# A change to a kernel

A Trainium2 kernel in raw Bass. Each change is traced through the code before it is run; then its result is given, and at the end why.

## The inputs

The reference program's inputs, by name, type and shape:

~~~text
L0_attn_X: float32 [1, 1024, 256]
L0_attn_ln_w: float32 [256]
L0_attn_ln_b: float32 [256]
L0_attn_W_in: float32 [256, 768]
L0_attn_W_out: float32 [256, 256]
L0_ffn_Wg: float32 [8, 256, 256]
L0_ffn_Wu: float32 [8, 256, 256]
L0_ffn_Wd: float32 [8, 256, 256]
L0_ffn_Ga: float32 [2, 256, 64]
L0_ffn_Gb: float32 [2, 64, 256]
L0_ffn_Ua: float32 [2, 256, 64]
L0_ffn_Ub: float32 [2, 64, 256]
L0_ffn_Da: float32 [2, 256, 64]
L0_ffn_Db: float32 [2, 64, 256]
L0_ffn_Wr: float32 [256, 8]
L0_ffn_temperature: float32 [1]
L1_attn_Wq: float32 [256, 2048]
L1_attn_Wk: float32 [256, 2048]
L1_attn_Wv: float32 [256, 2048]
L1_attn_Wb: float32 [256, 16]
L1_attn_bb: float32 [16]
L1_attn_Wg: float32 [256, 2048]
L1_attn_Wo: float32 [2048, 256]
L1_attn_qconv_w: float32 [2048, 4]
L1_attn_qconv_b: float32 [2048]
L1_attn_kconv_w: float32 [2048, 4]
L1_attn_kconv_b: float32 [2048]
L1_attn_qn_w: float32 [128]
L1_attn_qn_b: float32 [128]
L1_attn_kn_w: float32 [128]
L1_attn_kn_b: float32 [128]
L1_ffn_gate_weight: float32 [16, 256]
L1_ffn_gate_up_weights: float32 [16, 352, 256]
L1_ffn_down_weights: float32 [16, 256, 176]
L1_ffn_shared_gate_up: float32 [704, 256]
L1_ffn_shared_down: float32 [256, 352]
~~~

## The kernel

This version passes the check below. Parts that the changes do not touch are left out, as marked.

~~~python
import math
from contextlib import ExitStack
import numpy as np
import concourse.bass as bass
import concourse.mybir as mybir
F32 = mybir.dt.float32
F32R = mybir.dt.float32r
BF16 = mybir.dt.bfloat16
ALU = mybir.AluOpType
ACT = mybir.ActivationFunctionType
AX = mybir.AxisListType.X
P = 128
T = 1024
# ... lines 14 to 16 left out
HALF = 512
# ... lines 18 to 30 left out
    def sem(self, name):
        handle = self.ctx.enter_context(self.nc.semaphore(f"{self.tag}_{name}"))
        self.numbers.append(handle.num)
        return handle
# ... lines 35 to 45 left out
FE = 256
FK = FE // P
# ... lines 48 to 63 left out
class GoldenFirst:
    def __init__(self, ring, w_out, w_out_loaded, raw_loaded, parts, sums, later, a_loaded):
# ... lines 66 to 68 left out
        self.a = flat[:, 0:3 * FK * P].rearrange("p (m k t) -> p m k t", m=3, k=FK)
        self.b = flat[:, 3 * FK * P:6 * FK * P].rearrange("p (m f) -> p m f", m=3)
# ... lines 71 to 73 left out
def attention_block(nc, x, xn, context, ident, neg_half, xT, tables, parts, w_v, sources, golden, golden_sources):
# ... lines 75 to 78 left out
    with Scope(nc, "attn") as s:
# ... lines 80 to 108 left out
        sem = s.sem
# ... lines 110 to 227 left out
        with nc.Block() as block:
# ... lines 229 to 381 left out
            def _(pe):
# ... lines 383 to 484 left out
                def weigh(w, odd):
                    h, r = divmod(w, ROUNDS)
                    t = 2 * r + odd
                    pe.wait_ge(exped, 4 * w + 3 + odd)
                    if t == 0 and h >= 1:
                        pe.wait_ge(ctx_copied, h)
                    for j in range(4):
                        i = pe.matmul(sums[j * VW:(j + 1) * VW, :], v[:, t, h, :],
                                      probs[:, (2 * w + odd) % PB, j * QUARTER:(j + 1) * QUARTER],
                                      start=(t == 0), stop=(t == NT - 1))
                    i.then_inc(summed, 1)
# ... lines 496 to 530 left out
                for n, q, k, w in rounds():
# ... lines 532 to 542 left out
                    if w is not None:
                        weigh(w, 0)
# ... lines 545 to 551 left out
                    if w is not None:
                        weigh(w, 1)
# ... lines 554 to 678 left out
            def _(dve):
                def variance(j):
                    dve.wait_ge(x_loaded[j], 16)
                    tiles = slice(2 * j, 2 * j + 2)
# ... lines 683 to 688 left out
                    dve.tensor_scalar(var[:, tiles, 0], mean_var[:, tiles, 1], EPS, None, ALU.add)
                    dve.tensor_scalar(var[:, tiles, 1], mean_var[:, tiles, 1], 1.0 + EPS, EPS * EPS, ALU.mult, ALU.add)\
# ... lines 691 to 776 left out
class Tail:
    JOBS = 4
    def __init__(self, s, tag, ident, neg_half, x, xn, x_parts, acc, turned, second_norm=True):
# ... lines 780 to 788 left out
        (self.first_var, self.second_var, self.first_rstd, self.second_rstd, self.taken, self.shifted, self.xn_ready,
         self.x_fixed, self.x_turned, self.high_done, self.low_done) = (s.sem(f"{tag}_{n}") for n in (
             "first_var", "second_var", "first_rstd", "second_rstd", "taken", "shifted", "xn_ready",
             "x_fixed", "x_turned", "high_done", "low_done"))
# ... lines 793 to 808 left out
    def dve_second(self, dve, j, x_free=None):
        dve.wait_ge(self.first_rstd, j + 1)
        if x_free is not None:
            dve.wait_ge(x_free, j + 1)
        for c in range(2):
            t = 2 * j + c
            i = dve.scalar_tensor_tensor(self.x[:, t, :], self.acc[j][:, c, :], self.rstd["first"][:, t:t + 1],
                                         self.x[:, t, :], ALU.mult, ALU.add)
        i.then_inc(self.taken, 1)
        self.minus_mean(dve, j, "first")
        dve.drain()
        self.variance(dve, j, "second", lambda c: self.x[:, 2 * j + c, :]).then_inc(self.second_var, 1)
# ... lines 821 to 831 left out
    def pool_first(self, pool, j):
        pool.wait_ge(self.first_var, j + 1)
        self.power(pool, j, "first").then_inc(self.first_rstd, 1)
# ... lines 835 to 843 left out
    def act_fix(self, act, j):
        for t in range(2 * j, 2 * j + 2):
            i = act.activation(self.x[:, t, :], self.x[:, t, :], ACT.Identity, bias=self.shift["first"][:, t:t + 1])
        i.then_inc(self.x_fixed, 1)
# ... lines 848 to 859 left out
NE = 8
# ... lines 861 to 864 left out
VISITS = [(0, e) for e in (2, 3, 4, 5, 6, 7, 0, 1)] + [(1, e) for e in range(NE)]
# ... lines 866 to 868 left out
PART_RING = 4
# ... lines 870 to 891 left out
        self.sp, self.pe, self.act, self.dve, self.pool, self.tail, self.numbers = sp, pe, act, dve, pool, tail, numbers
def golden_programs(nc, ident, neg_half, x, xn, context, x_parts, first, w_out_high, w_down_high_last, experts_raw, weights, earlier, w_dram, prefetch, used_numbers):
# ... lines 894 to 896 left out
    with Scope(nc, "gold") as s:
        w_down, w_down_low = over(nc, s, "w_down", [P, NE * FK, D])
        w_down_high_first = s.sb("w_down_high", [P, NE * FK // 2, D], F32R)
        gated = [xn[:, 2 * b:2 * b + 2, :].rearrange("p c d -> p (c d)") for b in range(2)]
        weight = [first.later[:, b, :] for b in range(4)]
# ... lines 902 to 907 left out
        with Scope(nc, "gold_first") as under:
            ctx_late = [under.sb(f"ctx_{n}", [P, T], F32R) for n in ("high", "low")]
            under.sb("between", [P, 8, T])
            a_T = under.sb("a_T", [P, 3, FK, P])
            product = [under.sb(f"product_sb{b}", [P, FK, FE]) for b in range(6)]
        mids = s.sb("mids", [P, NE * FK, T])
        with Scope(nc, "gold_second") as second:
            greater, same = (second.sb(n, [P, NT, NE, NE]) for n in ("greater", "same"))
        parts = [[s.sb(f"part{m}{b}", [P, HALF], F32R) for m in range(2)] for b in range(PART_RING)]
        a_sb, b_sb, a_loaded = first.a, first.b, first.a_loaded
        banks = first.sums + [s.ps(f"bank{n}", [P, HALF]) for n in range(2, 8)]
        bank = banks[4:8] + banks[0:4]
        w_rows = [first.later[0:NE, 2 + h, :] for h in range(2)]
        tail0 = Tail(s, "tail0", ident, neg_half, x, context, x_parts, bank[4:8], bank[0:4])
        tail1 = Tail(s, "tail1", ident, neg_half, x, context, x_parts, [banks[n] for n in (6, 2, 7, 3)],
                     [banks[n] for n in (0, 4, 1, 5)])
        ps_gate, ps_up = [bank[4], bank[0]], [bank[5], bank[1]]
        ps_product = [bank[n][:, :].rearrange("p (k f) -> p k f", k=FK) for n in (2, 3)]
        rows_ps = [bank[n][0:NE, :] for n in (6, 7)]
        logits = bank[2][:, 0:NT * NE].rearrange("p (c n) -> p c n", c=NT)
        sem = s.sem
        ctx_turned, ctx_high_done, ctx_low_done = sem("ctx_turned"), sem("ctx_high_done"), sem("ctx_low_done")
        summed0 = sem("summed0")
        a_turned, a_copied = sem("a_turned"), sem("a_copied")
        producted, evacuated, added = sem("producted"), sem("evacuated"), sem("added")
        fixed_loaded, down_loaded = sem("fixed_loaded"), sem("down_loaded")
# ... lines 934 to 939 stand in the diff
            sem(n) for n in ("scored", "z_ready", "e_ready", "d_ready", "f_ready", "w_ready"))
        w_turned, rows_ready, rows_stored = sem("w_turned"), sem("rows_ready"), sem("rows_stored")
        down_high, down_split = sem("down_high"), sem("down_split")
        high_done, low_dve, low_pool, used = sem("high_done"), sem("low_dve"), sem("low_pool"), sem("used")
# ... lines 944 to 950 stand in the diff
        def down_chunk(n):
            c = slice(4 * CHUNKS[n], 4 * CHUNKS[n] + 4)
            at = 4 * (CHUNKS[n] % 2)
            return w_down[:, c, :], (w_down_high_first, w_down_high_last)[CHUNKS[n] // 2][:, at:at + 4, :], w_down_low[:, c, :]
        def down_tile(n):
            return (w_down_high_first, w_down_high_last)[n // 8][:, n % 8, :], w_down_low[:, n, :]
        def low_of(load):
            return fixed[load - 6][1] if load in (6, 7) else ring[stream_of(load) % RING][1]
    def sp_program(sp):
        def load_expert(e, dst, done):
            for m, W in enumerate((Wg, Wu)):
                sp.dma_start(dst[:, m, :, :], W[e].rearrange("(k p) f -> p k f", p=P)).then_inc(done, 16)
        def stream(n, visits):
            sp.wait_ge(up_done, FK * visits)
            load_expert(STREAMED[n % 6], ring[n % RING][0], raw_loaded[n % RING])
# ... lines 966 to 972 stand in the diff
        sp.dma_start(temp[:, :], temperature.rearrange("(o n) -> o n", o=1).to_broadcast((P, 1))).then_inc(r_loaded, 16)
        sp.dma_start(order[:, :, :], earlier[0:NE, 0:NE].rearrange("(o a) b -> o a b", o=1).to_broadcast((P, NE, NE)))\
            .then_inc(r_loaded, 16)
        load_expert(STREAMED[2], ring[2][0], raw_loaded[2])
        for e in range(NL):
            load_expert(e, fixed[e][0], fixed_loaded)
        sp.dma_start(w_down[:, :, :].rearrange("p (e k) d -> p e k d", e=NE),
                     Wd.rearrange("e (k p) d -> p e k d", p=P)).then_inc(down_loaded, 16)
        for n in range(3, 9):
            stream(n, n - 2)
        sp.wait_ge(rows_ready, 2)
        for h in range(2):
            sp.dma_start(w_dram[:, h * HALF:(h + 1) * HALF], w_rows[h]).then_inc(rows_stored, 16)
        sp.wait_ge(rows_stored, 32)
        for v in range(len(VISITS)):
            load_row(v)
            if v in (3, 4, 6):
                n = {3: 9, 4: 10, 6: 11}[v]
                stream(n, n + 2)
        prefetch(sp)
    def pe_program(pe, linear):
        def turn_context(h):
# ... lines 995 to 1009 left out
        def turn_low_rank():
            pe.wait_ge(a_loaded, 16 * 2 * NL * 3)
            for m in range(3):
                for k in range(FK):
                    at = (FK * m + k) * P
                    i = pe.transpose(bank[at // HALF * 2][:, at % HALF:at % HALF + P], a_sb[:, m, k, :], ident[:, :])
            i.then_inc(a_turned, 1)
        def multiply_low_rank(n):
# ... lines 1018 to 1024 left out
            for k in range(FK):
# ... lines 1026 to 1047 left out
        def unit(v, f):
            half, load, u = VISITS[v][0], LOAD_OF_VISIT[v], FK * v + f
# ... lines 1050 to 1055 left out
            for m, ps, free, done in ((0, ps_gate, gate_free, gate_done), (1, ps_up, up_free, up_done)):
# ... lines 1057 to 1063 left out
        def combine(i):
            half, n = i // SRC, tiles[i]
            if on_dve[i]:
                pe.wait_ge(low_dve, sum(on_dve[:i + 1]))
            else:
                pe.wait_ge(low_pool, i + 1 - sum(on_dve[:i + 1]))
# ... lines 1070 to 1072 left out
            if i < SRC and i % 4 == 0:
                pe.wait_ge(down_split, i // 4 + 1)
            for c in range(4):
                j = 2 * half + c // 2
                o = matmul3(pe, tail1.acc[j][:, c % 2, :], [q[:, c * P:(c + 1) * P] for q in parts[i % PART_RING]],
                            down_tile(n),
                            i % SRC == 0 and c % 2 == 0, i % SRC == SRC - 1 and c % 2 == 1)
# ... lines 1080 to 1084 left out
        project_context(1, 1)
        for n in range(len(jobs)):
            multiply_low_rank(n)
        add_residual(2)
        add_residual(3)
        project_context(2, 0)
        tail0.pe_turn(pe, 0, a_copied, 1)
        project_context(3, 0)
        tail0.pe_turn(pe, 1, a_copied, 1)
        project_context(2, 1)
        project_context(3, 1)
        for v in range(len(VISITS)):
            unit(v, 0)
            if v == 2:
                turn_scores()
            if v == 7:
                turn_weights()
            if v == 1:
                tail0.pe_turn(pe, 2, evacuated, 5)
                tail0.pe_turn(pe, 3, evacuated, 6)
            unit(v, 1)
            if v == 1:
# ... lines 1107 to 1115 stand in the diff
        tail1.pe_turn(pe, 3, up_free, 2 * SRC)
    def act_program(act, linear):
        def split_high(load):
            n = stream_of(load)
            if n is None:
                act.wait_ge(added, 3 * (load - 6) + 2)
            else:
                act.wait_ge(raw_loaded[n % RING], 32 * (n // RING + 1))
            act.wait_ge(up_done, FK * ((load if load < 8 else load + 2) - 1))
            act.activation(high[load % 2][:, :, :, :], raw_of(load)[:, :, :, :], ACT.Copy).then_inc(w_high, 1)
        def context_high(h):
            act.wait_ge(ctx_turned, h + 1)
            act.activation(ctx_late[0][:, h * HALF:(h + 1) * HALF], bank[2 * h + 1][:, :], ACT.Copy).then_inc(ctx_high_done, 1)
        def copy_low_rank():
            act.wait_ge(a_turned, 1)
            flat = a_T[:, :, :, :].rearrange("p m k t -> p (m k t)")
            act.activation(flat[:, 0:HALF], bank[0][:, :], ACT.Copy)
            act.activation(flat[:, HALF:768], bank[2][:, 0:768 - HALF], ACT.Copy).then_inc(a_copied, 1)
        def copy_product(n):
            act.wait_ge(producted, n + 1)
            act.activation(product[n][:, :, :], ps_product[n % 2], ACT.Copy).then_inc(evacuated, 1)
        def copy_rows(done, count, out):
            for h in range(2):
                act.wait_ge(done, count(h))
                act.activation(w_rows[h], rows_ps[h], ACT.Copy).then_inc(out, 1)
        def silu(u):
            if u >= 2:
                act.wait_ge(up_free, u - 1)
            act.wait_ge(gate_done, u + 1)
            act.activation(gated[u % 2], ps_gate[u % 2][:, :], ACT.Silu).then_inc(gate_free, 1)
        def down_part(n):
            raw, high_part, _ = down_chunk(n)
            if n == 0:
                act.wait_ge(down_loaded, 16)
                act.wait_ge(added, len(jobs))
# ... lines 1151 to 1157 stand in the diff
                .then_inc(high_done, 1)
        context_high(0)
        context_high(1)
        copy_low_rank()
        for n in range(len(jobs)):
            copy_product(n)
        tail0.act_norm(act, 0)
        tail0.act_norm(act, 1)
        tail0.act_high(act, 0)
        tail0.act_high(act, 1)
        tail0.act_fix(act, 0)
        tail0.act_fix(act, 1)
        for v in range(len(VISITS)):
            if 1 <= v and v + 1 < len(VISITS) and LOAD_OF_VISIT[v + 1] > max(LOAD_OF_VISIT[:v + 1]):
                split_high(LOAD_OF_VISIT[v + 1])
            silu(2 * v)
            if v == 0:
                tail0.act_norm(act, 2)
            if v == 3:
                act.wait_ge(z_ready, 1)
                act.activation(ez[:, :, :], z[:, :, :], ACT.Exp, scale=-1.0).then_inc(e_ready, 1)
            if v == 4:
                act.wait_ge(d_ready, 1)
                act.activation(w[:, :, :], dist[:, :, :], ACT.Exp, scale=-1.0 / 0.1)
                act.activation(fb[:, :, :], dist[:, :, :], ACT.Exp, scale=-1.0 / 0.3).then_inc(f_ready, 1)
            if v == 15:
                source(0)
                source(1)
                source(2)
                source(3)
            silu(2 * v + 1)
            if v == 0:
                tail0.act_norm(act, 3)
                tail0.act_high(act, 2)
                tail0.act_high(act, 3)
            if v == 1:
                copy_rows(rows_scored, lambda h: h + 1, rows_copied)
                tail0.act_fix(act, 2)
                tail0.act_fix(act, 3)
            if v == 7:
                copy_rows(w_turned, lambda h: 1, rows_ready)
            if 8 <= v < 12:
# ... lines 1200 to 1216 stand in the diff
        for j in (2, 3):
            tail1.act_high(act, j)
        for j in (2, 3):
            tail1.act_fix(act, j)
    def dve_program(dve, linear):
        def split_low(load):
            dve.wait_ge(w_high, load - 1)
            dve.tensor_tensor(low_of(load)[:, :, :, :], raw_of(load)[:, :, :, :], high[load % 2][:, :, :, :].bitcast(F32),
                              ALU.subtract).then_inc(w_split, 1)
        def context_low(h):
            cols = slice(h * HALF, (h + 1) * HALF)
            dve.wait_ge(ctx_high_done, h + 1)
            dve.tensor_tensor(ctx_late[1][:, cols], bank[2 * h + 1][:, :], ctx_late[0][:, cols].bitcast(F32), ALU.subtract)\
                .then_inc(ctx_low_done, 1)
        def hidden(u):
            half = VISITS[u // FK][0]
            dve.wait_ge(gate_free, u + 1)
            dve.wait_ge(up_done, u + 1)
            if u == 6:
# ... lines 1236 to 1241 stand in the diff
            dve.tensor_tensor(low_part, raw, high_part.bitcast(F32), ALU.subtract).then_inc(down_split, 1)
        def source(i):
            half = i // SRC
            dve.wait_ge(high_done, i + 1)
            dve.tensor_tensor(parts[i % PART_RING][1][:, :], mids[:, tiles[i], half * HALF:(half + 1) * HALF],
                              parts[i % PART_RING][0][:, :].bitcast(F32), ALU.subtract).then_inc(low_dve, 1)
        def normalise(a):
            dve.tensor_reduce(total[:, :], a, axis=AX, op=ALU.add)
            dve.drain()
            dve.tensor_scalar(total[:, :], total[:, :], 1e-8, None, ALU.max)
            dve.drain()
            dve.reciprocal(total[:, :], total[:, :])
            dve.drain()
            return dve.tensor_tensor(a, a, col(total[:, :], NE), ALU.mult)
        def router():
            flat = "p a b -> p (a b)"
            dve.wait_ge(scored, 1)
            dve.tensor_scalar(z[:, :, :], logits, inv_temp[:, 0:1], -80.0, ALU.mult, ALU.max).then_inc(z_ready, 1)
            dve.drain()
            dve.tensor_scalar(zone[:, :, :], z[:, :, :], Z_LOWER, None, ALU.is_ge)
            dve.tensor_scalar(mask[:, :, :], z[:, :, :], Z_UPPER, None, ALU.is_le)
            dve.drain()
# ... lines 1264 to 1299 left out
        tail0.dve_second(dve, 0)
        tail0.dve_second(dve, 1)
# ... lines 1302 to 1310 left out
        tail0.dve_second(dve, 2)
        tail0.dve_second(dve, 3)
        tail0.dve_shift(dve, 2)
        steps = router()
        for v in range(len(VISITS)):
            if 1 <= v and v + 1 < len(VISITS) and LOAD_OF_VISIT[v + 1] > max(LOAD_OF_VISIT[:v + 1]):
                split_low(LOAD_OF_VISIT[v + 1])
            hidden(2 * v)
            if v == 0:
                tail0.dve_shift(dve, 3)
            if v == 15:
                source(0)
                source(1)
                source(2)
                source(3)
            if v >= 2:
                next(steps, None)
            hidden(2 * v + 1)
            if v == 0:
                tail0.dve_low(dve, 2)
                tail0.dve_low(dve, 3)
            if v >= 2:
# ... lines 1333 to 1351 stand in the diff
        for j in (2, 3):
            tail1.dve_second(dve, j, tail0.x_fixed)
        for j in (2, 3):
            tail1.dve_shift(dve, j)
        linear.convolve_first(dve, 0, 0, range(2))
        tail1.dve_low(dve, 2)
        linear.convolve_first(dve, 0, 0, range(2, 3))
        tail1.dve_low(dve, 3)
    def pool_program(pool, linear):
        def add_product(n):
            m, e = jobs[n]
            pool.wait_ge(evacuated, n + 1)
            if n == 0:
                pool.wait_ge(fixed_loaded, 32 * NL)
            if n == 2:
                pool.wait_ge(down_loaded, 16)
            dst = fixed[e][0][:, m, :, :] if m < 2 else w_down[:, FK * e:FK * e + FK, :]
            pool.tensor_tensor(dst, dst, product[n][:, :, :], ALU.add).then_inc(added, 1)
        def weigh(u):
            v, half = u // FK, VISITS[u // FK][0]
            if u % FK == 0:
                pool.wait_ge(row_loaded[v % 4], 16 * (v // 4 + 1))
            pool.wait_ge(up_free, u + 1)
            out = mids[:, tiles[u], half * HALF:(half + 1) * HALF]
            pool.tensor_tensor(out, out, weight[v % 4], ALU.mult).then_inc(weighted, 1)
        def source(i):
            half = i // SRC
            pool.wait_ge(high_done, i + 1)
            pool.tensor_tensor(parts[i % PART_RING][1][:, :], mids[:, tiles[i], half * HALF:(half + 1) * HALF],
                               parts[i % PART_RING][0][:, :].bitcast(F32), ALU.subtract).then_inc(low_pool, 1)
        pool.sem_clear(range(min(used_numbers), max(used_numbers) + 1))
        tail0.pool_first(pool, 0)
        tail0.pool_first(pool, 1)
        tail0.pool_second(pool, 0)
        tail0.pool_second(pool, 1)
        tail0.pool_first(pool, 2)
        tail0.pool_first(pool, 3)
        tail0.pool_second(pool, 2)
        tail0.pool_second(pool, 3)
# ... lines 1391 to 1405 stand in the diff
            tail1.pool_first(pool, j)
        for j in (2, 3):
            tail1.pool_second(pool, j)
    return Programs(sp_program, pe_program, act_program, dve_program, pool_program, tail1, s.numbers)
LH = 16
W_O_EARLY = 4
EARLY_LOADS = 15
HD = 128
TAPS = 4
EXP_AND_LN, SILU = 6, 18
class LinearAttention:
    def __init__(self, s, ident, neg_half, w, x_parts, x_tail, decay_dram, norm_dram, space, norm_row, norm_col, gated_out,
                 early):
        self.ident, self.neg_half, self.w, self.x_parts, self.x_tail = ident, neg_half, w, x_parts, x_tail
        self.norm_dram = norm_dram
        self.decay_dram, self.norm_row, self.norm_col, self.gated_out = decay_dram, norm_row, norm_col, gated_out
        self.wq, self.wk, self.wv, self.taps, self.wb, self.bias, self.early_loaded = early
        sb, ps, sem = s.sb, s.ps, s.sem
        self.parts = {m: [sb(f"part_{m}{q}", [P, DK, n], F32R) for q in range(2)]
                      for m, n in (("q", HD), ("k", HD), ("v", 2 * HD), ("b", LH), ("gate", HD))}
        self.wg = [sb(f"w_gate{b}", [P, DK, HD]) for b in range(2)]
        self.conv = [sb(f"conv_{m}", [P, T]) for m in "qk"]
# ... lines 1428 to 1496 left out
    def sp(self, sp, prefetch, prefetch_rest):
# ... lines 1498 to 1508 left out
            sp.dma_start(self.wv[p % 2][:, :, :], self.cols_of("v", 2 * p, 2)).then_inc(self.v_loaded[p % 2], 16)
        def load_gate(h):
            if h >= 2:
                sp.wait_ge(self.g_split, h - 1)
            sp.dma_start(self.wg[h % 2][:, :, :], self.cols_of("gate", h, 1)).then_inc(self.g_loaded[h % 2], 16)
        def load_mix(h):
            if h >= 3:
                sp.wait_ge(self.probs_done, h - 2)
                sp.wait_ge(self.v_dec_done, h - 2)
            sp.dma_start(self.mix[h % 3][:, :, :].rearrange("p c t -> p (c t)"), self.decay_of(0, h)).then_inc(self.m_loaded[h % 3], 16)
        def load_decay(h):
            if h >= 2:
                sp.wait_ge(self.o_done, h - 1)
            sp.dma_start(self.q_dec[h % 2][:, :], self.decay_of(1, h)).then_inc(self.e_loaded[h % 2], 16)
        def store_stats(h):
            sp.wait_ge(self.stats_copied, h + 1)
            sp.dma_start(self.norm_dram[h].rearrange("(r t) -> r t", t=P), self.stat_rows[:, :]).then_inc(self.stats_stored, 16)
        def load_norms(h):
            sp.wait_ge(self.stats_stored, 16 * (h + 1))
            if h >= 1:
                sp.wait_ge(self.q_scaled, h)
            sp.dma_start(self.norm_rows, self.norm_dram[h:h + 1, :].to_broadcast((P, 2 * T))).then_inc(self.norms_loaded, 16)
# ... lines 1531 to 1543 stand in the diff
            if self.live(n - 1) and n > 1:
                store_stats(n - 1)
                load_norms(n - 1)
            if 2 <= n + 1 < LH:
                load_qk(n + 1)
            if n + 1 < LH:
                load_mix(n + 1)
            if n % 2 == 0 and 1 <= n // 2 + 1 < LH // 2:
                load_v(n // 2 + 1)
            if 1 <= n < LH:
                load_gate(n)
            if self.live(n - 1):
                load_decay(n - 1)
        sp.wait_ge(self.q_T_done, LH)
        prefetch_rest(sp)
    def project_half(self, pe, m, half, out):
        cols = slice(half * HALF, (half + 1) * HALF)
        for k in range(DK):
            i = matmul3(pe, out[:, cols], [q[:, k, :] for q in self.parts[m]], [q[:, k, cols] for q in self.x_parts], k == 0,
                        k == DK - 1)
        return i
    def project_z(self, pe, half):
# ... lines 1566 to 1570 left out
    def project_values(self, pe, pair, first, tiles):
        for c in tiles:
# ... lines 1573 to 1588 left out
    def pe(self, pe):
# ... lines 1590 to 1597 left out
        def sum_decay():
            pe.wait_ge(self.rest_ready, 1)
            pe.wait_ge(self.upto_ready, 1)
            rest = self.log_rest.rearrange("p c h -> p (c h)")
            flat = [q.rearrange("p c h -> p (c h)") for q in self.ps_sum]
            pe.matmul(flat[0], self.upto, rest, start=True, stop=True)
            pe.matmul(flat[1], self.ones, rest, start=True, stop=True)
            pe.matmul(flat[2], rest, self.upto, start=True, stop=True).then_inc(self.summed, 1)
# ... lines 1606 to 1715 left out
                    i.then_inc(self.scored_half, 1)
            i.then_inc(self.scored, 1)
        def last_outputs():
            h = LH - 1
            pe.wait_ge(self.q_dec_done, h + 1)
            pe.wait_ge(self.gated, h)
            for c in range(NT):
                cols = slice(c * P, (c + 1) * P)
                if c == 0:
                    pe.wait_ge(self.probs_half, 1)
                if c == NT // 2:
                    pe.wait_ge(self.probs_done, h + 1)
                i = pe.matmul(pair[2][:, cols], self.v_rows[h // 2 % 2][:, c, h % 2, :], self.probs[:, c, :], start=True,
                              stop=(c == 0))
                if c:
                    if c < NT - 1:
                        pe.wait_ge(self.state_steps, c)
                    else:
                        pe.wait_ge(self.states_done, h + 1)
                    i = pe.matmul(pair[2][:, cols], self.state[:, c, :], self.q_dec[h % 2][:, cols], start=False, stop=True)
            i.then_inc(self.o_done, 1)
        live = self.live
# ... lines 1738 to 1745 stand in the diff
            if live(n - 1):
                rows_q(n - 1)
            turn_k(n - 2)
            if live(n - 1):
                rows_k(n - 1)
            project_gate(n - 2)
            score(n - 2, n - 1 if live(n - 1) else None)
            key_values(n - 2)
            if live(n):
                project_q(n)
                project_k(n)
                project_v(n)
            else:
                project_gate(LH - 1)
                turn_k(LH - 1)
            outputs(n - 2)
        last_key_values()
        last_score()
        last_outputs()
    def high(self, act, m, src, done):
        act.activation(self.parts[m][0][:, :, :], src[:, :, :], ACT.Copy).then_inc(done, 1)
    def act_first(self, act):
# ... lines 1768 to 1783 left out
    def act(self, act):
# ... lines 1785 to 1846 left out
        def tap_q(h):
            act.wait_ge(self.q_acted, h)
            for half, projected, done in ((0, self.q_half_projected, self.q_half_tapped), (1, self.q_projected, self.q_tapped)):
                cols = slice(half * HALF, (half + 1) * HALF)
                act.wait_ge(projected, h if half == 0 else h + 1)
                act.activation(self.conv[0][:, cols], self.pair[3][:, cols], ACT.Identity, scale=self.taps[:, 0, h, TAPS - 1:TAPS],
                               bias=self.taps[:, 0, h, TAPS:TAPS + 1]).then_inc(done, 1)
# ... lines 1854 to 1862 left out
        def silu_q(h):
            act.wait_ge(self.q_conved, h + 1)
            if h >= 2:
                act.wait_ge(self.q_T_done, h - 1)
            act.activation(self.acted[h % 2], self.conv[0][:, :], ACT.Silu).then_inc(self.q_acted, 1)
        def silu_k(h):
            act.wait_ge(self.k_conved, h + 1)
            act.activation(self.conv[1][:, :], self.conv[1][:, :], ACT.Silu).then_inc(self.k_acted, 1)
        def copy_v(j):
            p, half = divmod(j, 2)
            act.wait_ge(self.v_projected, j + 1)
            if p >= 2 and half == 0:
                act.wait_ge(self.o_done, 2 * p - 2)
                act.wait_ge(self.v_dec_done, 2 * p - 2)
            act.activation(self.v_rows[p % 2][:, 4 * half:4 * half + 4, :, :].rearrange("p c m d -> p (c m d)"),
                           self.pair[2 if j == 1 else 0][:, :], ACT.Copy).then_inc(self.v_copied, 1)
        live = self.live
        self.tap_first(act, 0, 1)
        self.tap_first(act, 1, 1)
        high_q(1)
        high_k(1)
        silu_q(0)
# ... lines 1885 to 1893 stand in the diff
        silu_q(1)
        copy_v(1)
        silu_k(1)
        exp_mix(0)
        k_transposed(0)
        q_transposed(0)
        silu_gate(0)
        for n in self.STEPS[2:LH]:
            if live(n):
                high_q(n)
            if n > 2:
                k_transposed(n - 2)
            if live(n):
                high_k(n)
            if n > 2:
                silu_gate(n - 2)
            if n % 2 == 0 and live(n):
                high_v(n // 2)
            if live(n - 1):
                exp_mix(n - 1)
            if live(n):
                tap_q(n)
# ... lines 1916 to 1956 left out
    def dve(self, dve, between):
# ... lines 1958 to 1972 left out
        def mix_biases():
            dve.wait_ge(self.rows_ready, 1)
            dve.tensor_tensor(self.mix_bias[:, :, :], self.log_b, self.ps_sum[0], ALU.subtract)\
                .then_inc(self.bias_ready, 1)
# ... lines 1977 to 2001 left out
        def last_steps():
            h = LH - 1
            def probs_half(half):
                tiles = slice(half * NT // 2, (half + 1) * NT // 2)
                return dve.tensor_tensor(self.probs[:, tiles, :], self.tiled[1][:, tiles, :], self.mix[h % 3][:, tiles, :], ALU.mult)
# ... lines 2007 to 2074 left out
            read = self.k_rows[:, 0:NT - 1, :]
            dve.tensor_tensor(read, self.normed_k[:, 0:NT - 1, :], rows[0], ALU.mult)
            dve.drain()
            dve.tensor_tensor(read, read, rows[1], ALU.add).then_inc(self.k_rows_done, 1)
        def last_centre_q():
            dve.wait_ge(self.norms_loaded, 16 * LH)
            q = self.acted[(LH - 1) % 2].rearrange("p (c t) -> p c t", c=NT)
            dve.tensor_tensor(q, q, self.mean_rows, ALU.subtract).then_inc(self.q_centred, 1)
        def scale_q(h):
            dve.wait_ge(self.q_centred, h + 1)
            q = self.acted[h % 2].rearrange("p (c t) -> p c t", c=NT)
            dve.tensor_tensor(q, q, self.rstd_rows, ALU.mult).then_inc(self.q_scaled, 1)
        def first_decay_v():
            dve.wait_ge(self.mix_exped, 1)
            dve.wait_ge(self.v_copied, 2)
            last = self.mix[0][:, :, P - 1:P].to_broadcast((P, NT, HD))
            dve.tensor_tensor(self.v_dec[:, :, :], self.v_rows[0][:, :, 0, :], last, ALU.mult).then_inc(self.v_dec_done, 1)
        live = self.live
        self.convolve_first(dve, 1, 0, range(TAPS - 1))
        self.convolve_first(dve, 0, 1, range(TAPS - 1))
        self.convolve_first(dve, 1, 1, range(TAPS - 1))
        logits()
# ... lines 2097 to 2105 stand in the diff
        variances(1, 1, 2, self.k_rowed, self.k_rstd, self.k_var)
        first_decay_v()
        for n in self.STEPS[2:LH + 1]:
            if live(n - 1):
                copy_stats(n - 1)
            probs(n - 2)
            if n > 2 and live(n - 1):
                shift_k(n - 1)
            states(n - 2)
            if n == 2:
                shift_k(1)
            if live(n):
                convolve(n, 0, 3, self.q_tapped, self.q_conved)
                scale_q(n - 1)
                convolve(n, 1, 1, self.k_tapped, self.k_conved)
            else:
                last_rows_k()
                last_centre_q()
                scale_q(n - 1)
            gate(n - 2)
            if live(n):
                variances(n, 0, 3, self.q_rowed, self.stats_turned, self.q_var)
# ... lines 2128 to 2135 left out
    def pool_first(self, pool):
        self.low(pool, "q", self.wq[0], self.q_high, self.q_split, 1)
        self.low(pool, "k", self.wk[0], self.k_high, self.k_split, 1)
        self.low(pool, "v", self.wv[0], self.v_high, self.v_split, 1)
# ... lines 2140 to 2276 left out
NTILE = len(TILES)
TILE_ROWS = [min(P, FS - n * P) for n in range(ST)] + [P] * RT
W_RING, LOAD_RING, ROW_RING = 4, 2, 2
class LastTail(Tail):
# ... lines 2281 to 2288 left out
    def act_end(self, act, j):
        act.wait_ge(self.shifted, j + 1)
        self.act_fix(act, j)
# ... lines 2292 to 2322 left out
        for half in range(2):
# ... lines 2324 to 2339 left out
        for half in range(2):
# ... lines 2341 to 2359 left out
        before = self.order[:, :, :].rearrange("p (o i) j -> p o i j", o=1).to_broadcast(shape)
# ... lines 2361 to 2408 left out
        self.sp, self.pe, self.act_first, self.act, self.dve_first, self.dve, self.pool = (
            sp, pe, act_first, act, dve_first, dve, pool)
def late_programs(nc, ident, neg_half, x, x_parts, gated, w_o, space, router_sources, w_dram, weights, store, stored, linear):
    w_o_raw, w_o_low, w_o_loaded = w_o
    with Scope(nc, "late") as s:
        mids = s.sb("mids", [P, NTILE, T])
# ... lines 2415 to 2420 left out
        weight = [raw_space[:, :, :, :, :].rearrange("p q m k f -> p (q m k f)"),
# ... lines 2422 to 2428 left out
        xn = mids[:, RT - 2:RT, :].rearrange("p a (c d) -> p (a c) d", d=D)
        scratch = [mids[:, b:b + 2, :].rearrange("p a (c i j) -> p (a c) i j", i=NX, j=NX) for b in (RT - 7, RT - 5)]
        scratch.append(mids[0:NX, RT - 3, :])
# ... lines 2432 to 2439 left out
        sem = s.sem
# ... lines 2441 to 2444 left out
        row_loaded = [sem(f"row_loaded{b}") for b in range(ROW_RING)]
        w_turned, d_turned, w_high, d_high, w_split, d_split = (
            sem(n) for n in ("w_turned", "d_turned", "w_high", "d_high", "w_split", "d_split"))
        gate_done, up_done, gate_taken, up_taken, weighted = (
            sem(n) for n in ("gate_done", "up_done", "gate_taken", "up_taken", "weighted"))
# ... lines 2450 to 2462 left out
        def load_count(i):
            return 16 * sum(len(list(tile_loads(TILES[j], weights))) for j in range(i + 1) if j % LOAD_RING == i % LOAD_RING)
        def row_count(tile):
            return 16 * sum(len(list(expert_pieces(j))) for j in range(tile + 1) if j % ROW_RING == tile % ROW_RING)
        def low_count(on_dve, p, n, mine):
            upto = [d for q in range(p) for d in on_dve[q]] + on_dve[p][:n + 1]
            return sum(d == mine for d in upto)
        def cols_of(p):
            return slice(PASSES[p][0] * P, sum(PASSES[p]) * P)
        def width(p):
            return PASSES[p][1] * P
        def product_of(i, h):
            return mids[0:TILE_ROWS[i], TILES[i], h * HALF:(h + 1) * HALF]
# ... lines 2476 to 2490 left out
        def sum_source(p, i):
            rows = slice(0, TILE_ROWS[i])
            b, cols = place(NTILE, p, i)
            return mids[rows, TILES[i], cols_of(p)], [q[rows, cols] for q in sum_parts[b]]
        def sp_program(sp):
# ... lines 2496 to 2503 left out
            def load_rows(tile):
                if tile >= ROW_RING:
                    sp.wait_ge(weighted, 2 * (tile - ROW_RING + 1))
                for e, r, k, rows in expert_pieces(tile):
                    sp.dma_start(weight[tile % ROW_RING][rows, :], w_dram[e:e + 1, :].to_broadcast((k, T)))\
                        .then_inc(row_loaded[tile % ROW_RING], 16)
# ... lines 2510 to 2520 left out
            for j in range(Tail.JOBS):
                sp.wait_ge(last.x_fixed, j + 1)
# ... lines 2523 to 2665 left out
        def act_program(act):
            def sum_part(p, n):
# ... lines 2668 to 2676 left out
                else:
                    act.wait_ge(weighted, 2 * (n - ST) + (p > 0) + 1)
# ... lines 2679 to 2735 left out
            for i in range(FIRST, NTILE):
# ... lines 2737 to 2747 left out
                if 5 <= i < 9:
                    tail.act_fix(act, i - 5)
# ... lines 2750 to 2757 left out
        def dve_program(dve):
# ... lines 2759 to 2787 left out
            tail.dve_second(dve, 0)
            tail.dve_second(dve, 1)
# ... lines 2790 to 2801 left out
            tail.dve_second(dve, 2)
# ... lines 2803 to 2809 left out
            tail.dve_second(dve, 3)
# ... lines 2811 to 2845 left out
            last.dve_take(dve, 0, tail.x_fixed)
            sum_low(1, 11)
            last.dve_take(dve, 1, tail.x_fixed)
# ... lines 2849 to 2855 left out
            last.dve_take(dve, 2, tail.x_fixed)
# ... lines 2857 to 2859 left out
            last.dve_take(dve, 3, tail.x_fixed)
        def pool_program(pool):
# ... lines 2862 to 2867 left out
            def weigh(v):
                tile, h = divmod(v, 2)
                out = product_of(tile + ST, h)
                pool.wait_ge(row_loaded[tile % ROW_RING], row_count(tile))
                pool.wait_ge(up_taken, AT[tile + ST, h] + 1)
                pool.tensor_tensor(out, out, weight[tile % ROW_RING][:, h * HALF:(h + 1) * HALF], ALU.mult).then_inc(weighted, 1)
            for n in range(3, 13):
                out_low(1, n)
                if n in (5, 6):
                    tail.pool_first(pool, n - 5)
                if n in (8, 11):
                    tail.pool_second(pool, (8, 11).index(n))
            for n in range(LH):
                if not OUT_DVE[2][n]:
                    out_low(2, n)
                if n == 2:
                    tail.pool_first(pool, 2)
                if n == 5:
                    tail.pool_second(pool, 2)
            tail.pool_first(pool, 3)
            tail.pool_second(pool, 3)
            for v in range(2 * RT):
                weigh(v)
            for p in (1, 2):
                for n in range(0, NTILE, 2):
                    sum_low(p, n)
                    if p == 1 and n in (4, 6):
                        last.pool_first(pool, n // 2 - 2)
                    if p == 2 and n == 4:
                        last.pool_first(pool, 2)
            last.pool_first(pool, 3)
        return LatePrograms(sp_program, pe_program, act_first, act_program, dve_first, dve_program, pool_program)
def network(nc, a, rope_table, earlier_table, out):
# ... lines 2901 to 2910 left out
    with Scope(nc, "net") as net:
# ... lines 2912 to 2915 left out
        with Scope(nc, "early") as early:
# ... lines 2917 to 2941 left out
            with Scope(nc, "s0") as s:
# ... lines 2943 to 2949 left out
                first = GoldenFirst(ring, w_outs, golden_loaded, raw_loaded, parts, s.ps("sum", [P, 2 * HALF]),
# ... lines 2951 to 3021 left out
~~~

## The check

Each version is built for the chip and then run in the instruction-level simulator with its race detector on. The run must end, and the outputs must be finite and agree with the reference within bounds. A version can fail by a data race, a semaphore race, a deadlock, NaN or inf, wrong values, a read of memory that it has not written, or a refusal by the build. The simulator fills memory that was never written with NaN and refuses most reads of bytes that still belong to an earlier tile. The race detector takes semaphore waits and drains, with what follows from them, as order. Queue order serves between TensorE's matmuls and transposes, except in the row-tile case below; on another engine it does not order a compute instruction's write after an earlier compute instruction's read, whatever the distance. It also counts as data races, when nothing orders them, two engines on one PSUM bank and 32-partition quadrant, reads included; two matmuls from different row tiles of one tiling mode into one bank and quadrant; and two Pool instructions in which different Q7 cores both read or both write the same 16 partitions, the cores being counted from each operand's start partition. A wait on an engine's compute instruction covers its earlier compute instructions. Most reads of SBUF or PSUM bytes last written under another tensor's name are refused, padding included.

## Change 1, to the kernel above

~~~diff
--- before.py
+++ after.py
@@ -934,6 +934,7 @@
         w_high, w_split = sem("w_high"), sem("w_split")
         gate_done, up_done, gate_free, up_free = sem("gate_done"), sem("up_done"), sem("gate_free"), sem("up_free")
         weighted, row_loaded = sem("weighted"), [sem(f"row_loaded{b}") for b in range(4)]
+        weighted_dve = sem("weighted_dve")
         r_loaded, wr_split, rows_scored, rows_copied = (
             sem(n) for n in ("r_loaded", "wr_split", "rows_scored", "rows_copied"))
         scored, z_ready, e_ready, d_ready, f_ready, w_ready = (
@@ -944,7 +945,8 @@
         jobs = [(m, e) for e in range(NL) for m in range(3)]
         tiles = [FK * e + f for _, e in VISITS for f in range(FK)]
         SRC = NE * FK
-        on_dve = [i < SRC or i - SRC in (0, 1, 2, 3, 11, 13, 15) for i in range(2 * SRC)]
+        weighs_on_dve = [u >= 13 and u % 2 == 1 for u in range(2 * SRC)]
+        on_dve = [i < SRC or i - SRC in (0, 1, 2, 4, 6, 13, 15) for i in range(2 * SRC)]
         CHUNKS = (1, 2, 3, 0)
         def raw_of(load):
             return fixed[load - 6][0] if load in (6, 7) else ring[stream_of(load) % RING][0]
@@ -966,7 +968,10 @@
         def load_row(v):
             half, e = VISITS[v]
             if v >= 4:
-                sp.wait_ge(weighted, FK * (v - 3))
+                on_vector = sum(weighs_on_dve[:FK * (v - 3)])
+                sp.wait_ge(weighted, FK * (v - 3) - on_vector)
+                if on_vector:
+                    sp.wait_ge(weighted_dve, on_vector)
             sp.dma_start(weight[v % 4], w_dram[e:e + 1, half * HALF:(half + 1) * HALF].to_broadcast((P, HALF)))\
                 .then_inc(row_loaded[v % 4], 16)
         sp.dma_start(wr[:, :, :], Wr.rearrange("(k p) n -> p k n", p=P)).then_inc(r_loaded, 16)
@@ -1107,9 +1112,9 @@
                 score()
         for i in range(2 * SRC):
             combine(i)
-            if i == SRC + 6:
+            if i == SRC + 8:
                 tail1.pe_turn(pe, 0, up_free, 2 * SRC)
-            if i == SRC + 8:
+            if i == SRC + 10:
                 tail1.pe_turn(pe, 1, up_free, 2 * SRC)
         linear.pe_first(pe)
         tail1.pe_turn(pe, 2, up_free, 2 * SRC)
@@ -1151,7 +1156,10 @@
             act.activation(high_part, raw, ACT.Copy).then_inc(down_high, 1)
         def source(i):
             half = i // SRC
-            act.wait_ge(weighted, i + 1)
+            if weighs_on_dve[i]:
+                act.wait_ge(weighted_dve, sum(weighs_on_dve[:i + 1]))
+            else:
+                act.wait_ge(weighted, i + 1 - sum(weighs_on_dve[:i + 1]))
             if i >= PART_RING:
                 act.wait_ge(used, i - PART_RING + 1)
             act.activation(parts[i % PART_RING][0][:, :], mids[:, tiles[i], half * HALF:(half + 1) * HALF], ACT.Copy)\
@@ -1200,17 +1208,16 @@
                 down_part(v - 8)
         for i in range(PART_RING, 2 * SRC):
             source(i)
-            if i == SRC + 7:
+            if i == SRC + 10:
                 tail1.act_norm(act, 0)
-            if i == SRC + 8:
+            if i == SRC + 11:
                 tail1.act_norm(act, 1)
-            if i == SRC + 9:
+            if i == SRC + 12:
                 tail1.act_high(act, 0)
-            if i == SRC + 11:
+            if i == SRC + 13:
                 tail1.act_high(act, 1)
-            if i == SRC + 13:
-                tail1.act_fix(act, 0)
-                tail1.act_fix(act, 1)
+        tail1.act_fix(act, 0)
+        tail1.act_fix(act, 1)
         linear.act_first(act)
         for j in (2, 3):
             tail1.act_norm(act, j)
@@ -1236,6 +1243,11 @@
                 dve.wait_ge(added, len(jobs))
             dve.tensor_tensor(mids[:, tiles[u], half * HALF:(half + 1) * HALF], gated[u % 2], ps_up[u % 2][:, :],
                               ALU.mult).then_inc(up_free, 1)
+        def weigh(u):
+            v, half = u // FK, VISITS[u // FK][0]
+            dve.wait_ge(row_loaded[v % 4], 16 * (v // 4 + 1))
+            out = mids[:, tiles[u], half * HALF:(half + 1) * HALF]
+            dve.tensor_tensor(out, out, weight[v % 4], ALU.mult).then_inc(weighted_dve, 1)
         def down_part(n):
             raw, high_part, low_part = down_chunk(n)
             dve.wait_ge(down_high, n + 1)
@@ -1333,19 +1345,25 @@
                 next(steps, None)
             if 8 <= v < 12:
                 down_part(v - 8)
-        for i in range(PART_RING, SRC + PART_RING):
+            if v >= 12:
+                weigh(4 * v - 35)
+                weigh(4 * v - 33)
+        for i in range(PART_RING, SRC + 3):
             source(i)
+            if i in (5, 7):
+                weigh(i + 24)
         for j in (0, 1):
             tail1.dve_first(dve, j, used, SRC)
-        for j in (0, 1):
-            tail1.dve_second(dve, j, tail0.x_fixed)
+        source(SRC + 4)
+        tail1.dve_second(dve, 0, tail0.x_fixed)
+        source(SRC + 6)
+        tail1.dve_second(dve, 1, tail0.x_fixed)
         for j in (0, 1):
             tail1.dve_shift(dve, j)
         for j in (0, 1):
             tail1.dve_low(dve, j)
-        for i in range(SRC + PART_RING, 2 * SRC):
-            if on_dve[i]:
-                source(i)
+        source(SRC + 13)
+        source(SRC + 15)
         linear.dve_first(dve)
         for j in (2, 3):
             tail1.dve_first(dve, j, used, 2 * SRC)
@@ -1391,15 +1409,17 @@
         for n in range(len(jobs)):
             add_product(n)
         for u in range(2 * SRC):
-            weigh(u)
-        tail1.pool_first(pool, 0)
-        tail1.pool_first(pool, 1)
+            if not weighs_on_dve[u]:
+                weigh(u)
         for i in range(SRC, 2 * SRC):
             if not on_dve[i]:
                 source(i)
-            if i == SRC + 4:
+            if i == SRC + 3:
+                tail1.pool_first(pool, 0)
+                tail1.pool_first(pool, 1)
+            if i == SRC + 5:
                 tail1.pool_second(pool, 0)
-            if i == SRC + 5:
+            if i == SRC + 7:
                 tail1.pool_second(pool, 1)
         linear.pool_first(pool)
         for j in (2, 3):
@@ -1531,13 +1551,13 @@
         load_qk(1)
         sp.wait_ge(self.x_tail.low_done, 4)
         load_gate(0)
-        store_stats(0)
         sp.wait_ge(self.rows_ready, 1)
         for dram, rows in zip(self.decay_dram, self.sum_rows):
             sp.dma_start(dram.rearrange("(h c) t -> c h t", h=LH), rows).then_inc(self.rows_stored, 16)
-        load_norms(0)
         sp.wait_ge(self.rows_stored, 32)
         load_mix(0)
+        store_stats(0)
+        load_norms(0)
         for n in self.STEPS:
             if n == 3:
                 prefetch(sp)
@@ -1738,8 +1758,8 @@
         finish_first()
         rows_q(0)
         rows_k(0)
+        sum_decay()
         second_q()
-        sum_decay()
         project_k(1)
         project_v(1)
         for n in self.STEPS[2:LH + 1]:
@@ -1885,9 +1905,9 @@
         silu_k(0)
         copy_v(0)
         exp_logit()
-        tap_q(1)
         decay_rows()
         act.add_instruction(mybir.InstLoadActFuncSet(act_func_set_id=SILU, name=act.bass.get_next_instruction_name()))
+        tap_q(1)
         high_gate(0)
         tap(1, 1, 1, self.k_projected, self.k_rowed, self.k_tapped)
         norm_k(0)
@@ -2097,9 +2117,9 @@
         variances(0, 0, 3, self.q_rowed, self.stats_turned, self.q_var)
         decay_logs()
         variances(0, 1, 0, self.k_rowed, self.k_rstd, self.k_var)
+        mix_biases()
         copy_stats(0)
         convolve(1, 0, 3, self.q_tapped, self.q_conved, shift_k)
-        mix_biases()
         convolve(1, 1, 1, self.k_tapped, self.k_conved)
         variances(1, 0, 3, self.q_rowed, self.stats_turned, self.q_var)
         scale_q(0)
~~~

### Trace

**Step 1. Inventory.**
- Semaphores: `weighted_dve` is added.
- `weighs_on_dve` is true for odd u from 13 to 31 (10 units). `on_dve` past SRC=16 becomes 0, 1, 2, 4, 6, 13, 15.
- SP `load_row`: the wait on `weighted` is split over two counters.
- PE: `tail1.pe_turn` 0 and 1 move to after combine 24 and 26.
- ACT `source`: split wait. `act_norm` moves to 26 and 27, `act_high` to 28 and 29, `act_fix` to after the loop.
- DVE: a new in-place `weigh` on `mids`; sources are interleaved with tail1.
- Pool: skips the DVE units; `pool_first` after 19, `pool_second` after 21 and 23.
- Linear SP: `store_stats(0)` and `load_norms(0)` follow `load_mix(0)`.
- Linear PE: `sum_decay` precedes `second_q`. ACT: `tap_q(1)` follows the table load. DVE: `mix_biases` precedes `copy_stats(0)`.

**Step 2. Is each unit weighed once, in counting order?** `weigh(4 * v - 35)` and `weigh(4 * v - 33)` give 13, 15 at v=12; 17, 19; 21, 23; and 25, 27 at v=15. `weigh(i + 24)` gives 29 and 31. That is ten ascending units, and Pool takes the other 22 in ascending order. ACT `source(13)` waits for `weighted_dve` 1. Source 28 waits for `weighted` 29-8=21, and Pool's 21st unit is 28. Source 31 waits for `weighted_dve` 10. Every count names its own unit.

**Step 3. Row ring.** `load_row(4)` needs 2 units, all Pool. `load_row(10)` needs 14 units: `weighted` 13 and `weighted_dve` 1. `load_row(15)` needs 24: 18 and 6. Row v replaces row v-4, whose last unit is 2v-7, inside the first 2v-6 units; both readers are covered. Could two loads on one `row_loaded[b]` confuse a DVE wait? DVE `weigh(13)` waits for `row_loaded[2]` 32, and the next load on it (row 10) waits for that `weigh`. Later pairs repeat this, so no different load can meet the wait.

**Step 4. Does DVE block on a row it must itself release?** At v=14 `weigh(21)` needs row 10, which needs unit 13, issued at v=12; `weigh(23)` needs row 11 and unit 15. At v=15 rows 12 and 13 need units 17 and 19. `weigh(29)` needs row 14 and unit 21; `weigh(31)` needs row 15 and unit 23. Each is earlier in the DVE queue. Pool needs only rows and `up_free`. No cycle.

**Step 5. Is `hidden(u)` finished before `weigh(u)` reads it?** Both run on VectorE, and the Trainium skill (VectorE: DVE Perf Modes) says the pipeline flush alone does not make a same-engine read-after-write safe, while a semaphore or one intervening DVE operation removed the stale read. `hidden(25)` waits for `gate_free` 26, hence `silu(25)`, which waits for `up_free` 24, so `hidden(23)` is complete before `weigh(13)`. At v=15 `hidden(31)` implies `up_free` 30, so 25, 27 and 29 are covered.

For u=31: row 15 implies `weighted_dve` 6, that is `weigh(23)`, and so nothing after `hidden(29)`. `source(7)` waits for `high_done` 8, hence `used` 4, `combine(3)` and `low_dve` 4, which is `source(3)`, issued before `hidden(31)`. No printed wait ahead of `weigh(31)` names `hidden(31)`.

Between `hidden(31)` and `weigh(31)` stand at least weigh 25, 27, 29 and source 4 to 7: seven DVE operations. The check as stated denies queue order to a write after an earlier read; this pair is a read and a write after an earlier write, and `hidden(31)` does not read `mids`. `combine`'s lines 1070-1072 are left out and might add a wait. The place stays open, with distance on its side.

**Step 6. Other readers of `mids`.** DVE `source(13)` waits for `high_done` 14, and ACT's `source(13)` waited for `weighted_dve` 1, so the product has landed. Pool `source(19)` is ordered after DVE `weigh(19)` through `high_done` 20 in the same way. The `weigh` operands are SBUF tiles on all 128 partitions, both starting at partition 0, so they start in the same quadrant and are legal for VectorE.

**Step 7. Low halves.** DVE issues 0 to 18, then 20, 22, 29, 31. Pool issues 19, 21, 23 to 28, 30. These match `on_dve`, and `low_dve` and `low_pool` ascend with `combine`. Reuse of `parts[i % PART_RING]` is ordered: DVE source 20 waits for `high_done` 21, hence `used` 17, so `combine(16)` has finished reading.

**Step 8. Does the tail1 interleave close a cycle?** Pool 19 needs `used` 16. `pool_first` needs `dve_first`, which needs `used` 16 and follows DVE source 18. DVE source 20 needs `used` 17. `dve_second(0)` needs `first_rstd` 1, which Pool gives before source 21. `pool_second(0)` needs `second_var` 1, issued after source 20. DVE source 22 needs `used` 19. Pool 23 needs `used` 20, so `combine(19)`, already supplied. `pool_second(1)` follows `dve_second(1)`.

ACT source 26 needs `combine(22)`, and `act_norm(0)` follows it. PE turns 0 after `combine(24)`, whose low half is Pool's. ACT source 28 needs `used` 25, `combine(24)`, which precedes that turn. Source 29 needs `combine(25)`. `act_high(1)` needs the turn after `combine(26)`, whose ACT source precedes it. DVE `dve_low(1)` then finishes, and source 29 serves `combine(29)`. Combines 27 and 28 use Pool. No cycle in printed lines; the bodies of the tail helpers are largely left out.

**Step 9. `act_fix`.** It writes x on ScalarE, where `act_norm` may have read it. `act_high(1)` comes between, behind PE's turn, which has to follow `act_norm`; moving the fix later keeps that order.

**Step 10. Linear reorderings.** `decay_rows` needs `summed`, whose producer `sum_decay` now runs before `second_q`; `tap_q(1)` moves after it, so ACT and PE agree. `sum_decay` needs `rest_ready`, presumably from DVE `decay_logs`, ahead of `mix_biases`. `mix_biases` needs `rows_ready`, and no printed producer of it waits for `copy_stats(0)`. SP's `rows_ready` wait is likewise not behind `store_stats(0)` any more. Does `tap_q(1)` lose its table? It uses Identity, which the Trainium skill (ScalarE: Activation LUTs) lists as filler in every set. The bank placement of `ps_sum` against `second_q` is left out, so an overlap there cannot be excluded.

**Step 11. Weighing.** Counts, rings and the cross-engine interleave hold. The riskiest access is `weigh(31)` in place on `mids`: no printed semaphore wait covers `hidden(31)`, and only the seven intervening DVE operations, ending at `source(7)`, separate them. A data race reported there is the main alternative; a bank overlap at `sum_decay` comes next. Since the statement singles out writes after reads and the skill's measurement clears a read behind one intervening operation, a pass is forecast with modest confidence.

Verdict before the run: it passes the check (chance of passing: 62 in 100).

### Result

The version failed with a data race.

~~~text
RaceCondition: Single-core race (core 0)
READ(gold_mids) without proper synchronization with prior op WRITE(gold_mids) which is DVE instruction #349, but this READ is only synchronized with DVE instructions through #348.
Prior Instruction I-11753 : DVE TensorTensor wait:S[gold_up_done]>=32 out=[dt.float32@gold_mids_set+15872:[[16384, 128], [1, 512]]] in=[dt.float32@s0_xn_set+512:[[2048, 128], [1, 512]], dt.float32@gold_bank5_set:[[512, 128], [1, 512]]] op=AluOpType.mult  update:S[gold_up_free]++1
Current Instruction I-11769 : DVE TensorTensor wait:S[gold_row_loaded3]>=64 out=[dt.float32@gold_mids_set+15872:[[16384, 128], [1, 512]]] in=[dt.float32@gold_mids_set+15872:[[16384, 128], [1, 512]], dt.float32@s0_later_set+1536:[[2048, 128], [1, 512]]] op=AluOpType.mult  update:S[gold_weighted_dve]++1
~~~

## Trying a fix

Step 5 found this place: I-11753, DVE #349, is `hidden(31)` (`gold_up_done` 32); I-11769 is `weigh(31)` (`gold_row_loaded3` 64), synchronized only through #348. The DVE `weigh` dropped Pool's `up_free` wait; restoring it there covers all ten units.

~~~diff
--- before.py
+++ after.py
@@ -1247,4 +1247,5 @@
             v, half = u // FK, VISITS[u // FK][0]
             dve.wait_ge(row_loaded[v % 4], 16 * (v // 4 + 1))
+            dve.wait_ge(up_free, u + 1)
             out = mids[:, tiles[u], half * HALF:(half + 1) * HALF]
             dve.tensor_tensor(out, out, weight[v % 4], ALU.mult).then_inc(weighted_dve, 1)
~~~

`hidden(u)` raises `up_free` to u + 1, so the new wait orders its write before `weigh(u)`. Every such `hidden(u)` stands earlier in the DVE queue, so no cycle arises, and no count changes. The remaining risk is a second fault hidden behind this one, chiefly in the bank placement around `sum_decay` or in the left-out tail bodies, which keeps the chance well below certainty. Chance of passing: 77 in 100.

The patched version passed the check.

The run confirms that the wait closes the race and that the reordered linear and tail parts carry no further fault that the check reports; nothing was run on a chip. The patch cures the fault and keeps the whole change. For the other nine units earlier waits already gave this order, so there the line is redundant. It gives up only the freedom of `weigh(31)` to start before `hidden(31)` completes.

## Why change 1 failed

The rule that decides the case is the check's: semaphore waits and drains give order, and between compute instructions queue order serves only between TensorE's matmuls and transposes, except for two matmuls from different row tiles of one tiling mode into one bank and quadrant. Before the change Pool's `pool.wait_ge(up_free, u + 1)` protected the product, and the DVE `weigh` had no counterpart.

On a chip the harm is doubtful. The VectorE page measured stale reads between consecutive operations and says one intervening DVE operation removes them; at least seven stand here. On that measurement only the checker objects, though the page adds that AWS's compiler treats such a read as needing a semaphore.

The trace in hindsight. Step 5 reached the pair, counted the seven operations correctly and then left it open "with distance on its side". It took the sentence about a write after an earlier read as the limit of the rule, although the sentence before it is general. Step 11 repeated the error, using a chip measurement to clear a checker race. The missing wait was visible by setting DVE `weigh` beside Pool's, and the trace's own chain ended at `source(3)`. Step 5's reserve about lines 1070-1072 was fair, since they are not printed; the message settles it, because they hold no wait that reaches `hidden(31)`.

The other counts recheck: ten DVE units, `weighted` 21 for source 28, 18 and 6 for row 15. Step 11's second candidate, a bank overlap at `sum_decay`, did not show: the patched version keeps that order and passes.

To carry over. When work moves from one engine to the engine that produced its input, check that a semaphore wait or a drain still orders the producer's write before the read, whether directly or through other waits, and trace the last unit, since a lagging wait elsewhere may cover all earlier ones.
